# A change to a kernel

A Trainium2 kernel in raw Bass. Each change is traced through the code before it is run; then its result is given, and at the end why.

## The inputs

The reference program's inputs, by name, type and shape:

~~~text
x: float32 [16, 128, 256]
ctx_2048: float32 [16, 128, 256]
g_xattn: float32 [1]
g_ffn: float32 [1]
L0_xattn_gamma: float32 []
L0_ffn_gate_w: float32 [256, 768]
L0_ffn_up_w: float32 [256, 768]
L0_ffn_down_w: float32 [768, 256]
L0_ffn_gate_scale: float32 [768]
L0_ffn_up_scale: float32 [768]
L0_ffn_down_scale: float32 [256]
~~~

## The kernel

This version passes the check below.

~~~python
import concourse.bass as bass
from concourse import mybir
from contextlib import ExitStack
NB = 16
D = 128
L = 256
NH = 8
DH = D // NH
P = 128
LT = L // P
NG = 4
PAR = 2
FILLS = LT * NG
LEAD = 14
ASIDE = (LEAD + 2) % 4
RING = 7
TAIL = 3
ROWS = 4
SLOTW = 32
CH = 4
NCH = NB // CH
TOK = CH * P
I = 768
IT = I // P
HT = L // P
WD = 2
EPS = 1e-5
E4M3_MIN_EXP = 2.0 ** -6
E4M3_MAGIC = 1.5 * 2.0 ** 20
HALF = HT * I // 2
HALF_BINADES = (1, 2, 4, 5, 6, 8)
HALF_ROUNDED = (2, 3, 5, 6, 7, 8)
def fill_banks():
    total = NB * FILLS
    order = [("s", n) for n in range(LEAD)]
    for n in range(total):
        if n + LEAD < total:
            order.append(("s", n + LEAD))
        order.append(("t", n))
    table, held = {}, {}
    for at, (kind, n) in enumerate(order):
        bank = TAIL + n % 3 if kind == "t" and n + LEAD >= total else at % RING
        table[kind, n] = bank, held.get(bank)
        held[bank] = kind, n
    return table, held
def build(nc, x, ctx, g_xattn, g_ffn, gamma, gate_w, up_w, down_w, gate_scale, up_scale, down_scale, out):
    f32, f32r, bf16, f16, u32 = (mybir.dt.float32, mybir.dt.float32r, mybir.dt.bfloat16,
                                 mybir.dt.float16, mybir.dt.uint32)
    ALU = mybir.AluOpType
    ACT = mybir.ActivationFunctionType
    AX = mybir.AxisListType
    es = ExitStack()
    with es:
        def sb(name, shape, dt=f32):
            return es.enter_context(nc.sbuf_tensor(name, shape, dt))
        def sem(name):
            return es.enter_context(nc.semaphore(name))
        def sems(name, n):
            return [sem(f"{name}{j}") for j in range(n)]
        u_scr = nc.dram_tensor("u_scr", (NB, NH, SLOTW, L), f32, kind="Internal").ap()
        r_scr = nc.dram_tensor("r_scr", (NB, NH, L), f32, kind="Internal").ap()
        ident = sb("ident", [P, P])
        ident_b = sb("ident_b", [P, P], bf16)
        ones_b = sb("ones_b", [P, P], bf16)
        mask = sb("mask", [P, PAR])
        pick = sb("pick", [P, PAR])
        sel = sb("sel", [P, PAR, P], bf16)
        mhalf = sb("mhalf", [P, CH])
        x_sb = sb("x_sb", [P, NB, L])
        c_sb = sb("c_sb", [P, NB, L])
        km = sb("km", [P, 2, PAR, L])
        qn = sb("qn", [P, 2, L])
        qm = sb("qm", [P, 4, PAR, L])
        neg_max = sb("neg_max", [P, 2, FILLS * PAR, 2])
        nm_parts = sb("nm_parts", [P, LT, P], bf16)
        max_t = sb("max_t", [P, 2, L], bf16)
        p_t = sb("p_t", [P, 2, FILLS, PAR * L])
        v_t = sb("v_t", [P, 3, LT, NH, SLOTW])
        u_sb = sb("u_sb", [P, 2, PAR, L])
        u_n = sb("u_n", [P, 2, CH, L])
        r_n = sb("r_n", [P, 2, CH, L])
        s_sp = sb("s_sp", [P, 2, CH * NH * L // P])
        r_sp = sb("r_sp", [P, 2, CH * NH * L // P])
        r_inv = sb("r_inv", [P, 2, CH * NH * L // P])
        stats = sb("stats", [P, NB, 6])
        mv = sb("mv", [P, NB, 2])
        veps = sb("veps", [P, NB])
        rstd = sb("rstd", [P, NB])
        stats2 = sb("stats2", [P, NB, 6])
        mv2 = sb("mv2", [P, NB, 2])
        veps2 = sb("veps2", [P, NB])
        rstd2 = sb("rstd2", [P, NB])
        neg_m2 = sb("neg_m2", [P, NB])
        shift2 = sb("shift2", [P, NB])
        xn2 = sb("xn2", [P, CH, L])
        gates = sb("gates", [P, 3])
        tanhs = sb("tanhs", [P, 2])
        c_att = sb("c_att", [P, 1])
        gs = sb("gs", [P, IT])
        us = sb("us", [P, IT])
        gs_half = sb("gs_half", [P, IT])
        gus = sb("gus", [P, IT])
        ds_row = sb("ds_row", [P, L])
        w_all = sb("w_all", [P, 3, HT * I])
        w_exp = sb("w_exp", [P, 3, HT * I])
        w_gu = sb("w_gu", [P, 2, HT * I], f16)
        wg, wu = (w_gu[:, m].rearrange("p (t n) -> p t n", t=HT) for m in range(2))
        wd = sb("wd", [P, IT, L], f32r)
        f_hi = sb("f_hi", [P, IT, TOK], f32r)
        f_lo = sb("f_lo", [P, IT, TOK], f32r)
        x_t = w_exp[:].rearrange("p m n -> p (m n)")[:, 0:NCH * HT * TOK].bitcast(f16).rearrange(
            "p (c a t n) -> p c a t n", c=NCH, a=2, t=HT)
        th, ga, fu = (sb(name, [P, 2, TOK]) for name in ("th", "ga", "fu"))
        yo, o_sb = (p_t[:, 1, CH * m:CH * (m + 1), :].rearrange("p (s a) n -> p s (a n)", s=2) for m in range(2))
        ps = es.enter_context(nc.psum_tensor("ps", [P, 8, 512], f32))
        PS_U = PS_M = 7
        PS_T, PS_Y = 4, 6
        PS_T0 = 0
        fill_bank, last_fill = fill_banks()
        def gate_bank(n, m):
            return (2, 6)[m] if n == 0 else (0 if n % 2 else 2) + m
        GROUPS = ((0, 1), (1, 4), (4, 8), (8, 12), (12, 16))
        def group_of(b):
            return [n for n, (lo, hi) in enumerate(GROUPS) if lo <= b < hi][0]
        x_in = sems("x_in", len(GROUPS))
        c_in = sems("c_in", len(GROUPS))
        gates_in = sem("gates_in")
        scales_in = sem("scales_in")
        w_in = sems("w_in", 3)
        consts = sem("consts")
        masks_ok = sem("masks_ok")
        sel_ok = sem("sel_ok")
        tanh_ok = sem("tanh_ok")
        coef_ok = sem("coef_ok")
        st1_ok = sem("st1_ok")
        ag1_ok = sem("ag1_ok")
        v1_ok = sem("v1_ok")
        r1_ok = sem("r1_ok")
        qn_ok = sem("qn_ok")
        qm_ok = sem("qm_ok")
        k_ok = sem("k_ok")
        s_ok = sem("s_ok")
        max_ok = sem("max_ok")
        mx_hi = sem("mx_hi")
        mx_ok = sem("mx_ok")
        m_ok = sem("m_ok")
        mt_sb = sem("mt_sb")
        vt_sb = sem("vt_sb")
        st_ok = sem("st_ok")
        exp_ok = sem("exp_ok")
        pv_ok = sem("pv_ok")
        u_ok = sem("u_ok")
        u_out = sems("u_out", 4)
        sum_in = sems("sum_in", 2)
        inv_ok = sem("inv_ok")
        rec_ok = sem("rec_ok")
        rec_out = sems("rec_out", 2)
        un_in = sems("un_in", 2)
        rn_in = sems("rn_in", 2)
        att_ok = sem("att_ok")
        x1_ok = sem("x1_ok")
        w_and = sem("w_and")
        w_exp_ok = sem("w_exp_ok")
        w_sum = sem("w_sum")
        w_ok = sem("w_ok")
        st2_ok = sem("st2_ok")
        ag2_ok = sem("ag2_ok")
        v2_ok = sem("v2_ok")
        r2_ok = sem("r2_ok")
        sh2_ok = sem("sh2_ok")
        n2_ok = sem("n2_ok")
        t_ok = sem("t_ok")
        hi_ok = sem("hi_ok")
        lo_ok = sem("lo_ok")
        gu_ok = sem("gu_ok")
        th_ok = sem("th_ok")
        ga_ok = sem("ga_ok")
        fu_ok = sem("fu_ok")
        fh_ok = sem("fh_ok")
        fl_ok = sem("fl_ok")
        fl_last = sem("fl_last")
        y_ok = sem("y_ok")
        yo_ok = sem("yo_ok")
        o_ok = sem("o_ok")
        last_ok = sem("last_ok")
        out_ok = sem("out_ok")
        block = es.enter_context(nc.Block())
        @block.sync
        def _(sp):
            def load(src, dst, done, n):
                lo, hi = GROUPS[n]
                sp.dma_start(dst[:, lo:hi, :], src[lo:hi].rearrange("b p l -> p b l")).then_inc(done[n], 16)
            for n in range(2):
                load(x, x_sb, x_in, n)
                load(ctx, c_sb, c_in, n)
            for j, src in enumerate((g_xattn, g_ffn, gamma)):
                sp.dma_start(gates[:, j:j + 1], src.rearrange("(a c) -> a c", c=1).broadcast_to([P, 1])
                             ).then_inc(gates_in, 16)
            for n in range(2, len(GROUPS)):
                load(x, x_sb, x_in, n)
                load(ctx, c_sb, c_in, n)
            for m, w in enumerate((gate_w, up_w, down_w)):
                src = w.rearrange("(t p) n -> p t n", p=P)
                sp.dma_start(w_all[:, m].rearrange("p (t n) -> p t n", t=src.shape[1]), src).then_inc(w_in[m], 16)
            for dst, src in ((gs, gate_scale), (us, up_scale)):
                sp.dma_start(dst[:], src.rearrange("(t p) -> p t", p=P),
                             allow_slow_non_contiguous=True).then_inc(scales_in, 16)
            sp.dma_start(ds_row[:], down_scale.rearrange("(a c) -> a c", a=1).broadcast_to([P, L])
                         ).then_inc(scales_in, 16)
            def save_u(b):
                sp.wait_ge(u_ok, b + 1)
                for e in range(PAR):
                    dst = u_scr[b].rearrange("(g e) r q -> g e r q", e=PAR)[:, e]
                    sp.dma_start(dst, u_sb[:, b % 2, e, :]
                                 ).then_inc(u_out[b % 4], 16)
            def load_sums(c):
                for b in range(CH * c, CH * (c + 1)):
                    sp.wait_ge(u_out[b % 4], 32 * (b // 4 + 1))
                if c >= 2:
                    sp.wait_ge(inv_ok, c - 1)
                sp.dma_start(s_sp[:, c % 2, :], u_scr[CH * c:CH * (c + 1), :, 0, :].rearrange("b h q -> (b h) q")
                             ).then_inc(sum_in[c % 2], 16)
            def load_heads(c):
                if c >= 2:
                    sp.wait_ge(x1_ok, c - 1)
                for j in range(CH):
                    sp.dma_start(u_n[:, c % 2, j, :], u_scr[CH * c + j, :, 1:1 + DH, :]).then_inc(un_in[c % 2], 16)
            def save_reciprocals(c):
                sp.wait_ge(rec_ok, c + 1)
                sp.dma_start(r_scr[CH * c:CH * (c + 1)].rearrange("b h q -> (b h) q"), r_sp[:, c % 2, :]
                             ).then_inc(rec_out[c % 2], 16)
            def load_reciprocals(c):
                sp.wait_ge(rec_out[c % 2], 16 * (c // 2 + 1))
                for j in range(CH):
                    src = r_scr[CH * c + j].rearrange("h (a q) -> h a q", a=1).broadcast_to([NH, DH, L])
                    sp.dma_start(r_n[:, c % 2, j, :], src).then_inc(rn_in[c % 2], 16)
            for b in range(NB):
                save_u(b)
                c, k = divmod(b, CH)
                if k == 3:
                    load_sums(c)
                    load_heads(c)
                if k == 1 and c > 0:
                    save_reciprocals(c - 1)
                    load_reciprocals(c - 1)
            save_reciprocals(NCH - 1)
            load_reciprocals(NCH - 1)
            def store(c):
                if c < NCH - 2:
                    sp.wait_ge(o_ok, c + 1)
                for q in range(CH):
                    if c >= NCH - 2:
                        sp.wait_ge(last_ok, 1 if c < NCH - 1 else 2 + q // 2)
                    sp.dma_start(out[CH * c + q], o_sb[:, c % 2, L * q:L * (q + 1)]).then_inc(out_ok, 16)
            for c in range(NCH):
                store(c)
            sp.wait_ge(out_ok, 16 * NB)
        @block.gpsimd
        def _(pool):
            nc.gpsimd.memset(ident[:], 0.0).then_inc(consts, 1)
            pool.wait_ge(consts, 1)
            nc.gpsimd.affine_select(out=ident[:], in_=ident[:], compare_op=ALU.not_equal, fill=1.0, base=0,
                                    pattern=[[-1, P]], channel_multiplier=1).then_inc(consts, 1)
            nc.gpsimd.memset(mhalf[:], -0.5).then_inc(consts, 1)
            nc.gpsimd.memset(ones_b[:], 1.0).then_inc(consts, 1)
            pool.wait_ge(consts, 4)
            nc.gpsimd.tensor_copy(ident_b[:], ident[:]).then_inc(consts, 1)
            def pow_group(n):
                lo, hi = GROUPS[n]
                pool.wait_ge(ag1_ok, hi)
                nc.gpsimd.tensor_scalar(veps[:, lo:hi], mv[:, lo:hi, 1], EPS, None, ALU.add).then_inc(v1_ok, 1)
                pool.wait_ge(v1_ok, n + 1)
                nc.gpsimd.tensor_tensor(rstd[:, lo:hi], veps[:, lo:hi], mhalf[:, 0:hi - lo], ALU.pow).then_inc(r1_ok, 1)
            def keys(b):
                pool.wait_ge(masks_ok, 1)
                pool.wait_ge(c_in[group_of(b)], 16)
                if b >= 2:
                    pool.wait_ge(s_ok, FILLS * (b - 1))
                for e in range(PAR):
                    nc.gpsimd.tensor_scalar(km[:, b % 2, e, :], c_sb[:, b, :], mask[:, e:e + 1], 1.0,
                                            ALU.mult, ALU.mult).then_inc(k_ok, 1)
            def queries(b):
                pool.wait_ge(r1_ok, group_of(b) + 1)
                if b >= 2:
                    pool.wait_ge(s_ok, FILLS * (b - 1))
                nc.gpsimd.tensor_scalar(qn[:, b % 2, :], x_sb[:, b, :], mv[:, b, 0:1], rstd[:, b:b + 1],
                                        ALU.subtract, ALU.mult).then_inc(qn_ok, 1)
                if b >= 4:
                    pool.wait_ge(st_ok, FILLS * (b - 3))
                pool.wait_ge(qn_ok, b + 1)
                for e in range(PAR):
                    nc.gpsimd.tensor_scalar(qm[:, b % 4, e, :], qn[:, b % 2, :], mask[:, e:e + 1], 1.0,
                                            ALU.mult, ALU.mult).then_inc(qm_ok, 1)
            keys(0)
            pow_group(0)
            queries(0)
            keys(1)
            pow_group(1)
            queries(1)
            nc.gpsimd.memset(nm_parts[:], 0.0).then_inc(consts, 1)
            nc.gpsimd.memset(v_t[:].rearrange("p s t h c -> p (s t h c)"), 0.0).then_inc(consts, 1)
            pool.wait_ge(consts, 7)
            nc.gpsimd.memset(v_t[:].rearrange("p s t h c -> p (s t h) c")[:, :, 0:1], 1.0).then_inc(consts, 1)
            def rounded(k):
                m, part = k // 2, slice(HALF * (k % 2), HALF * (k % 2 + 1))
                raw, exp = w_all[:, m, part], w_exp[:, m, part]
                to = wd[:].rearrange("p t n -> p (t n)")[:, part] if m == WD else w_gu[:, m, part]
                pool.wait_ge(w_exp_ok, k + 1)
                nc.gpsimd.tensor_tensor(raw, raw, exp, ALU.add).then_inc(w_sum, 1)
                pool.wait_ge(w_sum, k + 1)
                nc.gpsimd.tensor_tensor(to, raw, exp, ALU.subtract).then_inc(w_ok, 1)
            def attention(c):
                pool.wait_ge(un_in[c % 2], 16 * CH * (c // 2 + 1))
                pool.wait_ge(rn_in[c % 2], 16 * CH * (c // 2 + 1))
                u, r = (a[:, c % 2].rearrange("p h l -> p (h l)") for a in (u_n, r_n))
                nc.gpsimd.tensor_tensor(u, u, r, ALU.mult).then_inc(att_ok, 1)
                pool.wait_ge(att_ok, c + 1)
                x1 = x_sb[:, CH * c:CH * (c + 1), :].rearrange("p h l -> p (h l)")
                nc.gpsimd.tensor_tensor(x1, u, x1, ALU.add).then_inc(x1_ok, 1)
            def rstd_chunk(c):
                pool.wait_ge(ag2_ok, CH * (c + 1))
                at = slice(CH * c, CH * (c + 1))
                nc.gpsimd.tensor_scalar(neg_m2[:, at], mv2[:, at, 0], -1.0, None, ALU.mult)
                nc.gpsimd.tensor_scalar(veps2[:, at], mv2[:, at, 1], EPS, None, ALU.add).then_inc(v2_ok, 1)
                pool.wait_ge(v2_ok, c + 1)
                nc.gpsimd.tensor_tensor(rstd2[:, at], veps2[:, at], mhalf[:], ALU.pow).then_inc(r2_ok, 1)
                pool.wait_ge(r2_ok, c + 1)
                nc.gpsimd.tensor_tensor(shift2[:, at], neg_m2[:, at], rstd2[:, at], ALU.mult).then_inc(sh2_ok, 1)
            def norm_apply_first():
                for t in range(CH):
                    q = t
                    nc.gpsimd.tensor_scalar(xn2[:, q, :], x_sb[:, t, :], mv2[:, t, 0:1], rstd2[:, t:t + 1],
                                            ALU.subtract, ALU.mult).then_inc(n2_ok, 1)
            for b in range(NB):
                if b + 2 < NB:
                    if b + 2 in (2, 4, 8, 12) and group_of(b + 2) > 1:
                        pow_group(group_of(b + 2))
                    keys(b + 2)
                    queries(b + 2)
                if b in HALF_ROUNDED:
                    rounded(HALF_ROUNDED.index(b))
                if b == 9:
                    attention(0)
                if b == 12:
                    rstd_chunk(0)
                    norm_apply_first()
                if b == 13:
                    attention(1)
            rstd_chunk(1)
            attention(2)
            def result(c):
                pool.wait_ge(yo_ok, c + 1)
                x1 = x_sb[:, CH * c:CH * (c + 1), :].rearrange("p h l -> p (h l)")
                nc.gpsimd.tensor_tensor(o_sb[:, c % 2, :], yo[:, c % 2, :], x1, ALU.add).then_inc(o_ok, 1)
            for c in range(NCH):
                for it in range(IT):
                    if c == NCH - 1 and it == IT - 1:
                        break
                    n = IT * c + it
                    pool.wait_ge(fh_ok, n + 1)
                    nc.gpsimd.tensor_tensor(f_lo[:, it, :], fu[:, it % 2, :], f_hi[:, it, :].bitcast(f32),
                                            ALU.subtract).then_inc(fl_ok, 1)
                    if c == 0 and it == 4:
                        rstd_chunk(2)
                    if c == 1 and it == 2:
                        attention(3)
                    if c == 2 and it == 0:
                        rstd_chunk(3)
                    if it == 4 and 0 < c < NCH - 1:
                        result(c - 1)
        @block.scalar
        def _(act):
            act.wait_ge(gates_in, 48)
            nc.scalar.activation(tanhs[:], gates[:, 0:2], ACT.Tanh).then_inc(tanh_ok, 1)
            def max_out(b):
                act.wait_ge(m_ok, b + 1)
                if b >= 2:
                    act.wait_ge(st_ok, FILLS * (b - 1))
                nc.scalar.copy(max_t[:, b % 2, :], ps[:, PS_M, 0:L]).then_inc(mt_sb, 1)
            def v_out(b):
                act.wait_ge(consts, 8)
                if b >= 3:
                    act.wait_ge(pv_ok, b - 2)
                src = ps[:, PS_M, L:2 * L].rearrange("p (t h d) -> p t h d", t=LT, h=NH)
                nc.scalar.copy(v_t[:, b % 3, :, :, 1:1 + DH], src).then_inc(vt_sb, 1)
            def exps(b, i):
                n = FILLS * b + i
                act.wait_ge(st_ok, n + 1)
                if b >= 2 and i == 0:
                    act.wait_ge(pv_ok, b - 1)
                nc.scalar.activation(p_t[:, b % 2, i, :], ps[:, fill_bank["t", n][0], :], ACT.Exp,
                                     scale=DH ** -0.5).then_inc(exp_ok, 1)
            def u_save(b):
                act.wait_ge(pv_ok, b + 1)
                if b >= 2:
                    act.wait_ge(u_out[(b - 2) % 4], 32 * ((b - 2) // 4 + 1))
                nc.scalar.copy(u_sb[:, b % 2].rearrange("p e q -> p (e q)"), ps[:, PS_U, :]).then_inc(u_ok, 1)
            def gate_tanh(n, it):
                act.wait_ge(gu_ok, n + 1)
                if n >= 2:
                    act.wait_ge(ga_ok, n - 1)
                nc.scalar.activation(th[:, it % 2, :], ps[:, gate_bank(n, 0), :], ACT.Tanh,
                                     scale=gs_half[:, it:it + 1]).then_inc(th_ok, 1)
            def fused_high(n, it):
                act.wait_ge(fu_ok, n + 1)
                nc.scalar.copy(f_hi[:, it, :], fu[:, it % 2, :]).then_inc(fh_ok, 1)
            def chunk_high(c):
                act.wait_ge(t_ok, c + 1)
                nc.scalar.copy(x_t[:, c, 0], ps[:, PS_T:PS_T + HT, :]).then_inc(hi_ok, 1)
            def norm_apply(c):
                act.wait_ge(sh2_ok, c + 1)
                act.wait_ge(t_ok, c)
                for q in range(CH):
                    t = CH * c + q
                    nc.scalar.activation(xn2[:, q, :], x_sb[:, t, :], ACT.Identity, bias=shift2[:, t:t + 1],
                                         scale=rstd2[:, t:t + 1]).then_inc(n2_ok, 1)
            max_out(0)
            v_out(0)
            for b in range(NB):
                for i in range(FILLS):
                    exps(b, i)
                    if i == 3 and b > 0:
                        u_save(b - 1)
                    if i == 5 and b + 1 < NB:
                        max_out(b + 1)
                        v_out(b + 1)
                    if i == 5 and b + 1 == NB:
                        act.wait_ge(coef_ok, 2)
                        gate_tanh(0, 0)
            for c in range(NCH):
                for it in range(IT):
                    n = IT * c + it
                    if n > 0:
                        gate_tanh(n, it)
                        fused_high(n - 1, (it - 1) % IT)
                    if n == 1:
                        u_save(NB - 1)
                    if it == 2 and c + 1 < NCH:
                        norm_apply(c + 1)
                    if it == 4 and c + 1 < NCH:
                        chunk_high(c + 1)
            fused_high(IT * NCH - 1, IT - 1)
        @block.vector
        def _(v):
            def stats_group(n):
                lo, hi = GROUPS[n]
                v.wait_ge(x_in[n], 16)
                for b in range(lo, hi):
                    nc.vector.bn_stats(stats[:, b, :], x_sb[:, b, :]).then_inc(st1_ok, 1)
                for b in range(lo, hi):
                    v.wait_ge(st1_ok, b + 1)
                    nc.vector.bn_aggr(mv[:, b, :], stats[:, b, :]).then_inc(ag1_ok, 1)
            def reduce_max(b, i):
                n = FILLS * b + i
                t, g = divmod(i, NG)
                v.wait_ge(s_ok, n + 1)
                at = PAR * (NG * t + g)
                nc.vector.tensor_reduce(neg_max[:, b % 2, at:at + PAR, 0],
                                        ps[:, fill_bank["s", n][0], :].rearrange("p (e l) -> p e l", e=PAR),
                                        axis=AX.X, op=ALU.max, negate=True).then_inc(max_ok, 1)
            def split_max(b):
                v.wait_ge(max_ok, FILLS * (b + 1))
                v.wait_ge(consts, 6)
                if b:
                    v.wait_ge(m_ok, b)
                parts = nm_parts[:].rearrange("p t (g r) -> p (t g) r", g=NG)
                high, low = (parts[:, :, r:ROWS:2] for r in range(2))
                pair = neg_max[:, b % 2].rearrange("p (m e) r -> p m e r", e=PAR)
                with nc.allow_low_precision(reason="the two bf16 parts add up to the float32 maximum"):
                    nc.vector.tensor_reduce(high, pair[:, :, :, 0:1], axis=AX.X, op=ALU.max).then_inc(mx_hi, 1)
                v.wait_ge(mx_hi, 2 * b + 1)
                nc.vector.tensor_reduce(pair[:, :, :, 1], parts[:, :, 0:ROWS].rearrange("p m (e r) -> p m e r", r=2)[:, :, :, 0:1],
                                        axis=AX.X, op=ALU.max, negate=True).then_inc(mx_hi, 1)
                v.wait_ge(mx_hi, 2 * b + 2)
                with nc.allow_low_precision(reason="the two bf16 parts add up to the float32 maximum"):
                    nc.vector.tensor_reduce(low, pair, axis=AX.X, op=ALU.add).then_inc(mx_ok, 1)
            def binades(k):
                m, part = k // 2, slice(HALF * (k % 2), HALF * (k % 2 + 1))
                raw, exp = w_all[:, m, part], w_exp[:, m, part]
                v.wait_ge(w_in[m], 16)
                nc.vector.tensor_scalar(exp.bitcast(u32), raw.bitcast(u32), 0x7F800000, None,
                                        ALU.bitwise_and).then_inc(w_and, 1)
                v.wait_ge(w_and, k + 1)
                nc.vector.tensor_scalar(exp, exp, E4M3_MIN_EXP, E4M3_MAGIC,
                                        ALU.max, ALU.mult).then_inc(w_exp_ok, 1)
            def reciprocals(c):
                v.wait_ge(sum_in[c % 2], 16 * (c // 2 + 1))
                nc.vector.reciprocal(r_inv[:, c % 2, :], s_sp[:, c % 2, :]).then_inc(inv_ok, 1)
                v.wait_ge(inv_ok, c + 1)
                if c >= 2:
                    v.wait_ge(rec_out[c % 2], 16 * (c // 2))
                nc.vector.tensor_scalar(r_sp[:, c % 2, :], r_inv[:, c % 2, :], c_att[:, 0:1], None,
                                        ALU.mult).then_inc(rec_ok, 1)
            def norm_chunk(c):
                v.wait_ge(x1_ok, c + 1)
                tiles = range(CH * c, CH * (c + 1))
                for t in tiles:
                    nc.vector.bn_stats(stats2[:, t, :], x_sb[:, t, :]).then_inc(st2_ok, 1)
                for t in tiles:
                    v.wait_ge(st2_ok, t + 1)
                    nc.vector.bn_aggr(mv2[:, t, :], stats2[:, t, :]).then_inc(ag2_ok, 1)
            def chunk_low(c, bank=PS_T):
                v.wait_ge(hi_ok, c + 1)
                nc.vector.tensor_tensor(x_t[:, c, 1], ps[:, bank:bank + HT, :], x_t[:, c, 0],
                                        ALU.subtract).then_inc(lo_ok, 1)
            v.wait_ge(consts, 4)
            nc.vector.tensor_reduce(mask[:], ident[:].rearrange("p (g e d) -> p e g d", g=NG, e=PAR),
                                    axis=AX.XY, op=ALU.add).then_inc(masks_ok, 1)
            pairs = ident[:].rearrange("p (g r) -> p g r", g=NG)
            for e in range(PAR):
                nc.vector.tensor_reduce(pick[:, e:e + 1], pairs[:, :, 2 * e:2 * e + 2], axis=AX.XY,
                                        op=ALU.add).then_inc(sel_ok, 1)
            v.wait_ge(sel_ok, 2)
            for e in range(PAR):
                nc.vector.tensor_scalar(sel[:, e, :], ones_b[:], pick[:, e:e + 1], None, ALU.mult).then_inc(sel_ok, 1)
            stats_group(0)
            stats_group(1)
            def between(b):
                if b == 0:
                    v.wait_ge(tanh_ok, 1)
                    nc.vector.tensor_tensor(c_att[:], tanhs[:, 0:1], gates[:, 2:3], ALU.mult).then_inc(coef_ok, 1)
                if b in (0, 3, 7):
                    stats_group({0: 2, 3: 3, 7: 4}[b])
                if b in HALF_BINADES:
                    binades(HALF_BINADES.index(b))
                if b in (7, 11, 15):
                    v.wait_ge(coef_ok, 1)
                    reciprocals((b - 7) // CH)
                if b == 9:
                    v.wait_ge(scales_in, 48)
                    nc.vector.tensor_scalar(ds_row[:], ds_row[:], tanhs[:, 1:2], None, ALU.mult)
                    nc.vector.tensor_scalar(gs_half[:], gs[:], 0.5, None, ALU.mult).then_inc(coef_ok, 1)
                    v.wait_ge(coef_ok, 2)
                    nc.vector.tensor_tensor(gus[:], gs_half[:], us[:], ALU.mult).then_inc(coef_ok, 1)
                if b == 12:
                    norm_chunk(0)
            for b in range(NB):
                for i in range(FILLS):
                    reduce_max(b, i)
                    if i == 0 and b > 1:
                        split_max(b - 1)
                    if i == 1 and b > 0:
                        between(b - 1)
                if b in (0, NB - 1):
                    split_max(b)
            between(NB - 1)
            v.wait_ge(t_ok, 1)
            nc.vector.tensor_copy(x_t[:, 0, 0], ps[:, PS_T0:PS_T0 + HT, :]).then_inc(hi_ok, 1)
            chunk_low(0, PS_T0)
            norm_chunk(1)
            v.wait_ge(coef_ok, 3)
            def scale_out(c):
                v.wait_ge(y_ok, c + 1)
                if c >= 2:
                    v.wait_ge(o_ok, c - 1)
                scale = ds_row[:].rearrange("p (a b l) -> p a b l", a=1, b=1).broadcast_to([P, 2, 2, L])
                nc.vector.tensor_tensor(yo[:, c % 2, :].rearrange("p (a b l) -> p a b l", a=2, b=2),
                                        ps[:, PS_Y:PS_Y + 2, :].rearrange("p a (b l) -> p a b l", b=2),
                                        scale, ALU.mult).then_inc(yo_ok, 1)
            for c in range(NCH):
                for it in range(IT):
                    n = IT * c + it
                    v.wait_ge(th_ok, n + 1)
                    nc.vector.scalar_tensor_tensor(ga[:, it % 2, :], th[:, it % 2, :], 1.0,
                                                   ps[:, gate_bank(n, 0), :], ALU.add, ALU.mult).then_inc(ga_ok, 1)
                    v.wait_ge(ga_ok, n + 1)
                    if n >= 2:
                        v.wait_ge(fl_ok, n - 1)
                    nc.vector.scalar_tensor_tensor(fu[:, it % 2, :], ps[:, gate_bank(n, 1), :],
                                                   gus[:, it:it + 1], ga[:, it % 2, :],
                                                   ALU.mult, ALU.mult).then_inc(fu_ok, 1)
                    if c == 0 and it == 4:
                        reciprocals(3)
                    if c > 0 and it == 1:
                        scale_out(c - 1)
                    if c == NCH - 1 and it == 3:
                        v.wait_ge(yo_ok, c)
                        v.wait_ge(out_ok, 16 * CH * (c - 1))
                        x1 = x_sb[:, CH * (c - 1):CH * c, :].rearrange("p h l -> p (h l)")
                        nc.vector.tensor_tensor(o_sb[:, (c - 1) % 2, :], yo[:, (c - 1) % 2, :], x1,
                                                ALU.add).then_inc(last_ok, 1)
                    if it == 4 and c + 1 < NCH:
                        chunk_low(c + 1)
                    if (c, it) in ((0, 3), (1, 5)):
                        norm_chunk(c + 2)
            v.wait_ge(fh_ok, IT * NCH)
            nc.vector.tensor_tensor(f_lo[:, IT - 1, :], fu[:, (IT - 1) % 2, :], f_hi[:, IT - 1, :].bitcast(f32),
                                    ALU.subtract).then_inc(fl_last, 1)
            v.wait_ge(o_ok, NCH - 2)
            last = (NCH - 1) % 2
            for n in range(2):
                half = slice(2 * L * n, 2 * L * (n + 1))
                y, o = yo[:, last, half], o_sb[:, last, half]
                v.wait_ge(y_ok, NCH + n)
                nc.vector.tensor_tensor(y.rearrange("p (b l) -> p b l", b=2),
                                        ps[:, PS_Y + n, :].rearrange("p (b l) -> p b l", b=2),
                                        ds_row[:].rearrange("p (b l) -> p b l", b=1).broadcast_to([P, 2, L]),
                                        ALU.mult).then_inc(yo_ok, 1)
                v.wait_ge(yo_ok, NCH + n)
                t = CH * (NCH - 1) + 2 * n
                nc.vector.tensor_tensor(o, y, x_sb[:, t:t + 2, :].rearrange("p h l -> p (h l)"),
                                        ALU.add).then_inc(last_ok, 1)
        @block.tensor
        def _(pe):
            def bank_free(held):
                if held is not None and held[0] == "s":
                    pe.wait_ge(max_ok, held[1] + 1)
                if held is not None and held[0] == "t":
                    pe.wait_ge(exp_ok, held[1] + 1)
            def scores(n):
                b, i = divmod(n, FILLS)
                t, g = divmod(i, NG)
                if i == 0:
                    pe.wait_ge(k_ok, PAR * (b + 1))
                    pe.wait_ge(qn_ok, b + 1)
                bank, held = fill_bank["s", n]
                bank_free(held)
                rows = slice(SLOTW * g, SLOTW * (g + 1))
                nc.tensor.matmul(ps[:, bank, :], qn[rows, b % 2, P * t:P * (t + 1)],
                                 km[rows, b % 2].rearrange("p e l -> p (e l)"), start=True, stop=True).then_inc(s_ok, 1)
            def scores_t(n):
                b, i = divmod(n, FILLS)
                t, g = i // NG, (i + ASIDE) % NG
                if i == 0:
                    pe.wait_ge(mt_sb, b + 1)
                    pe.wait_ge(qm_ok, PAR * (b + 1))
                bank, held = fill_bank["t", n]
                bank_free(held)
                rows, head = slice(SLOTW * g, SLOTW * (g + 1)), slice(SLOTW * g, SLOTW * g + ROWS)
                nc.tensor.matmul(ps[:, bank, :], c_sb[rows, b, P * t:P * (t + 1)],
                                 qm[rows, b % 4].rearrange("p e l -> p (e l)"), start=True, stop=False)
                for e in range(PAR):
                    last = nc.tensor.matmul(ps[:, bank, L * e:L * (e + 1)], sel[head, e, :], max_t[head, b % 2, :],
                                            start=False, stop=(e == PAR - 1))
                last.then_inc(st_ok, 1)
            def turn(b):
                pe.wait_ge(mx_ok, b + 1)
                pe.wait_ge(c_in[group_of(b)], 16)
                if b:
                    pe.wait_ge(mt_sb, b)
                    pe.wait_ge(vt_sb, b)
                if b >= 2:
                    pe.wait_ge(u_ok, b - 1)
                for t in range(LT):
                    nc.tensor.matmul(ps[:, PS_M, P * t:P * (t + 1)], nm_parts[:, t, :], ident_b[:],
                                     start=True, stop=True)
                for t in range(LT):
                    last = nc.tensor.transpose(ps[:, PS_M, L + P * t:L + P * (t + 1)], c_sb[:, b, P * t:P * (t + 1)],
                                               ident[:])
                last.then_inc(m_ok, 1)
            def weighted(b):
                pe.wait_ge(exp_ok, FILLS * (b + 1))
                pe.wait_ge(mt_sb, min(b + 2, NB))
                pe.wait_ge(vt_sb, min(b + 2, NB))
                if b:
                    pe.wait_ge(u_ok, b)
                for e in range(PAR):
                    for t in range(LT):
                        for g in range(NG):
                            i = NG * t + (g - ASIDE) % NG
                            last = nc.tensor.matmul(ps[SLOTW * g:SLOTW * (g + 1), PS_U, L * e:L * (e + 1)],
                                                    v_t[:, b % 3, t, PAR * g + e, :],
                                                    p_t[:, b % 2, i, L * e:L * (e + 1)],
                                                    start=(t == 0), stop=(t == LT - 1))
                last.then_inc(pv_ok, 1)
            def transposes(c, bank=PS_T):
                pe.wait_ge(n2_ok, CH * (c + 1))
                for q in range(CH):
                    for ht in range(HT):
                        last = nc.tensor.transpose(ps[:, bank + ht, P * q:P * (q + 1)],
                                                   xn2[:, q, P * ht:P * (ht + 1)], ident[:])
                last.then_inc(t_ok, 1)
            def gate_up(c, it):
                n = IT * c + it
                if it == 0:
                    pe.wait_ge(lo_ok, c + 1)
                if n >= 2:
                    pe.wait_ge(fu_ok, n - 1)
                for m, w in enumerate((wg, wu)):
                    for j in range(2 * HT):
                        ht, part = j // 2, j % 2
                        last = nc.tensor.matmul(ps[:, gate_bank(n, m), :], w[:, ht, P * it:P * (it + 1)],
                                                x_t[:, c, part, ht, :], start=(j == 0), stop=(j == 2 * HT - 1))
                last.then_inc(gu_ok, 1)
            pe.wait_ge(consts, 5)
            for n in range(LEAD - 3):
                scores(n)
            turn(0)
            pe.wait_ge(sel_ok, 4)
            for n in range(LEAD - 3, LEAD):
                scores(n)
            for b in range(NB):
                for i in range(0, FILLS, 2):
                    for n in range(FILLS * b + i, FILLS * b + i + 2):
                        if n + LEAD < FILLS * NB:
                            scores(n + LEAD)
                        scores_t(n)
                    if i == 4:
                        if b + 1 < NB:
                            turn(b + 1)
                    if i == 2 and b > 0:
                        weighted(b - 1)
                    if b == NB - 2 and i == 6:
                        pe.wait_ge(max_ok, FILLS * NB)
                        for bank in range(PS_T0, PS_T0 + HT):
                            bank_free(last_fill[bank])
                        transposes(0, PS_T0)
                    if b == NB - 1 and i == 2:
                        pe.wait_ge(w_ok, 6)
                        for m in range(2):
                            bank_free(last_fill[gate_bank(0, m)])
                        gate_up(0, 0)
                    if b == NB - 1 and i == 6:
                        gate_up(0, 1)
            weighted(NB - 1)
            def down(c, it):
                if c == NCH - 1 and it == IT - 1:
                    pe.wait_ge(fl_last, 1)
                else:
                    pe.wait_ge(fl_ok, IT * c + it + 1)
                if it == 0:
                    if c > 0:
                        pe.wait_ge(yo_ok, c)
                for q in range(CH):
                    for part, f in enumerate((f_hi, f_lo)):
                        last = nc.tensor.matmul(ps[:, PS_Y + q // 2, L * (q % 2):L * (q % 2 + 1)],
                                                f[:, it, P * q:P * (q + 1)], wd[:, it, :],
                                                start=(it == 0 and part == 0 and q % 2 == 0),
                                                stop=(it == IT - 1 and part == 1 and q % 2 == 1),
                                                skip_group_check=True)
                    if c == NCH - 1 and it == IT - 1 and q == 1:
                        last.then_inc(y_ok, 1)
                if it == IT - 1:
                    last.then_inc(y_ok, 1)
            for c in range(NCH):
                for it in range(IT):
                    if IT * c + it >= 2:
                        gate_up(c, it)
                    if c == 0 and it == 2:
                        pe.wait_ge(u_ok, NB)
                    if it >= 3:
                        down(c, it - 3)
                    elif c > 0:
                        down(c - 1, it + 3)
                    if it == 4 and c + 1 < NCH:
                        transposes(c + 1)
            for it in range(3, IT):
                down(NCH - 1, it)
_INS = ["x", "ctx_2048", "g_xattn", "g_ffn", "L0_xattn_gamma", "L0_ffn_gate_w", "L0_ffn_up_w", "L0_ffn_down_w",
        "L0_ffn_gate_scale", "L0_ffn_up_scale", "L0_ffn_down_scale"]
def kernel(**inputs):
    import numpy as np
    import concourse.bacc as bacc
    from concourse import mybir
    from concourse.bass_utils import run_bass_kernel_spmd
    nc = bacc.Bacc("TRN2", target_bir_lowering=False, num_devices=1)
    arrays, args = {}, []
    for name in _INS:
        a = np.ascontiguousarray(inputs[name])
        if a.ndim == 0:
            a = a.reshape(1)
        arrays[f"in_{name}"] = a
        args.append(nc.dram_tensor(f"in_{name}", a.shape, mybir.dt.from_np(a.dtype), kind="ExternalInput").ap())
    shape = (NB, D, L)
    result = nc.dram_tensor("out_x", shape, mybir.dt.float32, kind="ExternalOutput").ap()
    build(nc, *args, result)
    r = run_bass_kernel_spmd(nc, [arrays], core_ids=[0])
    return r.results[0]["out_x"]
~~~

## The check

Each version is built for the chip and then run in the instruction-level simulator with its race detector on. The run must end, and the outputs must be finite and agree with the reference within bounds. A version can fail by a data race, a semaphore race, a deadlock, NaN or inf, wrong values, a read of memory that it has not written, or a refusal by the build. The simulator fills memory that was never written with NaN and refuses most reads of bytes that still belong to an earlier tile.

## Change 1, to the kernel above

~~~diff
--- before.py
+++ after.py
@@ -12,9 +12,9 @@
 PAR = 2
 FILLS = LT * NG
 LEAD = 14
-ASIDE = (LEAD + 2) % 4
-RING = 7
-TAIL = 3
+ASIDE = 0
+RING = 8
+STEP = "ststststPststTstst"
 ROWS = 4
 SLOTW = 32
 CH = 4
@@ -30,16 +30,26 @@
 HALF = HT * I // 2
 HALF_BINADES = (1, 2, 4, 5, 6, 8)
 HALF_ROUNDED = (2, 3, 5, 6, 7, 8)
-def fill_banks():
+def bank_table():
     total = NB * FILLS
-    order = [("s", n) for n in range(LEAD)]
-    for n in range(total):
-        if n + LEAD < total:
-            order.append(("s", n + LEAD))
-        order.append(("t", n))
+    order = [("s", n) for n in range(LEAD - 3)] + [("T", 0)] + [("s", n) for n in range(LEAD - 3, LEAD)]
+    for b in range(NB):
+        at = {"s": FILLS * b + LEAD, "t": FILLS * b, "T": b + 1, "P": b - 1}
+        for kind in STEP:
+            if 0 <= at[kind] < (total if kind in "st" else NB):
+                order.append((kind, at[kind]))
+            at[kind] += 1
+    order.append(("P", NB - 1))
+    last_plain = order.index(("s", total - 1))
     table, held = {}, {}
     for at, (kind, n) in enumerate(order):
-        bank = TAIL + n % 3 if kind == "t" and n + LEAD >= total else at % RING
+        bank = at % RING
+        if at > last_plain:
+            bank = 2 + at % (RING - 2)
+        if kind == "t" and n >= total - FILLS:
+            bank = 3 + n % 3
+        if kind == "P" and n >= NB - 2:
+            bank = 7
         table[kind, n] = bank, held.get(bank)
         held[bank] = kind, n
     return table, held
@@ -113,10 +123,9 @@
         th, ga, fu = (sb(name, [P, 2, TOK]) for name in ("th", "ga", "fu"))
         yo, o_sb = (p_t[:, 1, CH * m:CH * (m + 1), :].rearrange("p (s a) n -> p s (a n)", s=2) for m in range(2))
         ps = es.enter_context(nc.psum_tensor("ps", [P, 8, 512], f32))
-        PS_U = PS_M = 7
         PS_T, PS_Y = 4, 6
         PS_T0 = 0
-        fill_bank, last_fill = fill_banks()
+        bank_of, last_use = bank_table()
         def gate_bank(n, m):
             return (2, 6)[m] if n == 0 else (0 if n % 2 else 2) + m
         GROUPS = ((0, 1), (1, 4), (4, 8), (8, 12), (12, 16))
@@ -376,25 +385,25 @@
                 act.wait_ge(m_ok, b + 1)
                 if b >= 2:
                     act.wait_ge(st_ok, FILLS * (b - 1))
-                nc.scalar.copy(max_t[:, b % 2, :], ps[:, PS_M, 0:L]).then_inc(mt_sb, 1)
+                nc.scalar.copy(max_t[:, b % 2, :], ps[:, bank_of["T", b][0], 0:L]).then_inc(mt_sb, 1)
             def v_out(b):
                 act.wait_ge(consts, 8)
                 if b >= 3:
                     act.wait_ge(pv_ok, b - 2)
-                src = ps[:, PS_M, L:2 * L].rearrange("p (t h d) -> p t h d", t=LT, h=NH)
+                src = ps[:, bank_of["T", b][0], L:2 * L].rearrange("p (t h d) -> p t h d", t=LT, h=NH)
                 nc.scalar.copy(v_t[:, b % 3, :, :, 1:1 + DH], src).then_inc(vt_sb, 1)
             def exps(b, i):
                 n = FILLS * b + i
                 act.wait_ge(st_ok, n + 1)
                 if b >= 2 and i == 0:
                     act.wait_ge(pv_ok, b - 1)
-                nc.scalar.activation(p_t[:, b % 2, i, :], ps[:, fill_bank["t", n][0], :], ACT.Exp,
+                nc.scalar.activation(p_t[:, b % 2, i, :], ps[:, bank_of["t", n][0], :], ACT.Exp,
                                      scale=DH ** -0.5).then_inc(exp_ok, 1)
             def u_save(b):
                 act.wait_ge(pv_ok, b + 1)
                 if b >= 2:
                     act.wait_ge(u_out[(b - 2) % 4], 32 * ((b - 2) // 4 + 1))
-                nc.scalar.copy(u_sb[:, b % 2].rearrange("p e q -> p (e q)"), ps[:, PS_U, :]).then_inc(u_ok, 1)
+                nc.scalar.copy(u_sb[:, b % 2].rearrange("p e q -> p (e q)"), ps[:, bank_of["P", b][0], :]).then_inc(u_ok, 1)
             def gate_tanh(n, it):
                 act.wait_ge(gu_ok, n + 1)
                 if n >= 2:
@@ -456,7 +465,7 @@
                 v.wait_ge(s_ok, n + 1)
                 at = PAR * (NG * t + g)
                 nc.vector.tensor_reduce(neg_max[:, b % 2, at:at + PAR, 0],
-                                        ps[:, fill_bank["s", n][0], :].rearrange("p (e l) -> p e l", e=PAR),
+                                        ps[:, bank_of["s", n][0], :].rearrange("p (e l) -> p e l", e=PAR),
                                         axis=AX.X, op=ALU.max, negate=True).then_inc(max_ok, 1)
             def split_max(b):
                 v.wait_ge(max_ok, FILLS * (b + 1))
@@ -607,13 +616,20 @@
                     pe.wait_ge(max_ok, held[1] + 1)
                 if held is not None and held[0] == "t":
                     pe.wait_ge(exp_ok, held[1] + 1)
+                if held is not None and held[0] == "T":
+                    pe.wait_ge(mt_sb, held[1] + 1)
+                    pe.wait_ge(vt_sb, held[1] + 1)
+                if held is not None and held[0] == "P":
+                    pe.wait_ge(u_ok, held[1] + 1)
             def scores(n):
+                if n >= FILLS * NB:
+                    return
                 b, i = divmod(n, FILLS)
                 t, g = divmod(i, NG)
                 if i == 0:
                     pe.wait_ge(k_ok, PAR * (b + 1))
                     pe.wait_ge(qn_ok, b + 1)
-                bank, held = fill_bank["s", n]
+                bank, held = bank_of["s", n]
                 bank_free(held)
                 rows = slice(SLOTW * g, SLOTW * (g + 1))
                 nc.tensor.matmul(ps[:, bank, :], qn[rows, b % 2, P * t:P * (t + 1)],
@@ -624,7 +640,7 @@
                 if i == 0:
                     pe.wait_ge(mt_sb, b + 1)
                     pe.wait_ge(qm_ok, PAR * (b + 1))
-                bank, held = fill_bank["t", n]
+                bank, held = bank_of["t", n]
                 bank_free(held)
                 rows, head = slice(SLOTW * g, SLOTW * (g + 1)), slice(SLOTW * g, SLOTW * g + ROWS)
                 nc.tensor.matmul(ps[:, bank, :], c_sb[rows, b, P * t:P * (t + 1)],
@@ -636,29 +652,25 @@
             def turn(b):
                 pe.wait_ge(mx_ok, b + 1)
                 pe.wait_ge(c_in[group_of(b)], 16)
-                if b:
-                    pe.wait_ge(mt_sb, b)
-                    pe.wait_ge(vt_sb, b)
-                if b >= 2:
-                    pe.wait_ge(u_ok, b - 1)
+                bank, held = bank_of["T", b]
+                bank_free(held)
                 for t in range(LT):
-                    nc.tensor.matmul(ps[:, PS_M, P * t:P * (t + 1)], nm_parts[:, t, :], ident_b[:],
+                    nc.tensor.matmul(ps[:, bank, P * t:P * (t + 1)], nm_parts[:, t, :], ident_b[:],
                                      start=True, stop=True)
                 for t in range(LT):
-                    last = nc.tensor.transpose(ps[:, PS_M, L + P * t:L + P * (t + 1)], c_sb[:, b, P * t:P * (t + 1)],
+                    last = nc.tensor.transpose(ps[:, bank, L + P * t:L + P * (t + 1)], c_sb[:, b, P * t:P * (t + 1)],
                                                ident[:])
                 last.then_inc(m_ok, 1)
             def weighted(b):
                 pe.wait_ge(exp_ok, FILLS * (b + 1))
-                pe.wait_ge(mt_sb, min(b + 2, NB))
-                pe.wait_ge(vt_sb, min(b + 2, NB))
-                if b:
-                    pe.wait_ge(u_ok, b)
+                pe.wait_ge(vt_sb, b + 1)
+                bank, held = bank_of["P", b]
+                bank_free(held)
                 for e in range(PAR):
                     for t in range(LT):
                         for g in range(NG):
                             i = NG * t + (g - ASIDE) % NG
-                            last = nc.tensor.matmul(ps[SLOTW * g:SLOTW * (g + 1), PS_U, L * e:L * (e + 1)],
+                            last = nc.tensor.matmul(ps[SLOTW * g:SLOTW * (g + 1), bank, L * e:L * (e + 1)],
                                                     v_t[:, b % 3, t, PAR * g + e, :],
                                                     p_t[:, b % 2, i, L * e:L * (e + 1)],
                                                     start=(t == 0), stop=(t == LT - 1))
@@ -690,28 +702,39 @@
             for n in range(LEAD - 3, LEAD):
                 scores(n)
             for b in range(NB):
-                for i in range(0, FILLS, 2):
-                    for n in range(FILLS * b + i, FILLS * b + i + 2):
-                        if n + LEAD < FILLS * NB:
-                            scores(n + LEAD)
-                        scores_t(n)
-                    if i == 4:
-                        if b + 1 < NB:
-                            turn(b + 1)
-                    if i == 2 and b > 0:
-                        weighted(b - 1)
-                    if b == NB - 2 and i == 6:
-                        pe.wait_ge(max_ok, FILLS * NB)
-                        for bank in range(PS_T0, PS_T0 + HT):
-                            bank_free(last_fill[bank])
-                        transposes(0, PS_T0)
-                    if b == NB - 1 and i == 2:
-                        pe.wait_ge(w_ok, 6)
-                        for m in range(2):
-                            bank_free(last_fill[gate_bank(0, m)])
-                        gate_up(0, 0)
-                    if b == NB - 1 and i == 6:
-                        gate_up(0, 1)
+                n, m = FILLS * b, FILLS * b + LEAD
+                scores(m)
+                scores_t(n)
+                scores(m + 1)
+                scores_t(n + 1)
+                scores(m + 2)
+                scores_t(n + 2)
+                scores(m + 3)
+                scores_t(n + 3)
+                if b > 0:
+                    weighted(b - 1)
+                if b == NB - 1:
+                    pe.wait_ge(w_ok, 6)
+                    for half in range(2):
+                        bank_free(last_use[gate_bank(0, half)])
+                    gate_up(0, 0)
+                scores(m + 4)
+                scores_t(n + 4)
+                scores(m + 5)
+                scores_t(n + 5)
+                if b + 1 < NB:
+                    turn(b + 1)
+                scores(m + 6)
+                scores_t(n + 6)
+                scores(m + 7)
+                scores_t(n + 7)
+                if b == NB - 2:
+                    pe.wait_ge(max_ok, FILLS * NB)
+                    for bank in range(PS_T0, PS_T0 + HT):
+                        bank_free(last_use[bank])
+                    transposes(0, PS_T0)
+                if b == NB - 1:
+                    gate_up(0, 1)
             weighted(NB - 1)
             def down(c, it):
                 if c == NCH - 1 and it == IT - 1:
~~~

### Trace

1. Hunks in order.
 - Constants: `ASIDE` 0, `RING` 8, `TAIL` removed, `STEP` added.
 - `bank_table` replaces `fill_banks`. It gives all 8 PSUM banks to scores (s), transposed scores (t), turns (T) and weighted sums (P).
 - `PS_U` and `PS_M` removed; `bank_of` and `last_use` added.
 - ACT readers (`max_out`, `v_out`, `exps`, `u_save`) and the DVE reader (`reduce_max`) look up banks.
 - `bank_free` gains cases T (`mt_sb`, `vt_sb`) and P (`u_ok`). `scores` returns for n >= 128.
 - `turn` and `weighted` lose fixed waits and gain `bank_free`.
 - The PE loop is written out, and `last_fill` becomes `last_use`.

2. Names and constants. The old `ASIDE` was (14+2)%4 = 0, so head grouping in `scores_t` and `weighted` is unchanged. Every old use of `PS_U`, `PS_M`, `fill_bank`, `last_fill` and `TAIL` is replaced. The loop name `half` avoids clobbering the new `m`.

3. Does the table's order equal the issue order? `STEP` is four "st", P, two "st", T, two "st". The loop issues four pairs, `weighted(b - 1)`, two pairs, `turn(b + 1)`, two pairs. The prologue is s0..s10, T0, s11..s13, matching `range(LEAD - 3)`, `turn(0)`, then the rest. P(-1) and T16 are skipped by the bounds and by `if b > 0` and `if b + 1 < NB`. Step 14 has s126 and s127 only; `scores(128)` onward returns. The orders agree.

4. First trips. Prologue positions are 0..14: s8 at position 8 takes bank 0 and waits `max_ok` 1; T0 at 11 takes bank 3, held by s3; s11..s13 take 4, 5, 6. Step 0: s14 bank 7 (held s7), t0 bank 0 (s8), s15 bank 1 (s9), t1 bank 2 (s10), s16 bank 3 (T0, waits `mt_sb` 1 and `vt_sb` 1), t2 bank 4, s17 bank 5, t3 bank 6, s18 bank 7, t4 bank 0 (t0, `exp_ok` 1), s19 bank 1, t5 bank 2, T1 at 27 bank 3 (s16, `max_ok` 17). `v_out(0)` waits `consts` 8, which Pool reaches after `queries(1)`; neither depends on s16.

5. Can `turn(1)` starve? It needs `mx_ok` 2. DVE runs `split_max(1)` after `reduce_max(2, 0)`, which is s16, issued four pairs earlier. It also waits `m_ok` 1, from `turn(0)`. In general `turn(b+1)` needs s(8b+16), while s(8b+19) has been issued. This closes.

6. Middle trip, step b. Eight positions after P(b-1) comes s(8b+21), which waits `u_ok` b. ACT does `u_save(b-1)` after `exps(b, 3)`, needing t(8b+3) and P(b-1), both issued. The old `turn(b+1)` waited on that count even earlier. Eight positions after T(b+1) comes t(8b+9), waiting `mt_sb` and `vt_sb` b+2; ACT gets there after `exps(b, 5)`, and `v_out(b+1)` needs `pv_ok` b-1, already issued. T(b+1) reuses the bank of t(8b+2), whose exp precedes the point where ACT blocks on `m_ok`.

7. Could SP close a cycle through `u_out`? At b=5 SP stops on `rec_ok` 1, which DVE gives after reducing s65. PE issues s65 in step 6, and the last P reuse before it is s61, needing `u_ok` 5. `u_save(4)` needs only the store of batch 2. At b=9 the stop is `rec_ok` 2, from s97 in step 10; s93 needs `u_ok` 9, whose `u_save(8)` needs the store of 6. At b=13 the stop is `rec_ok` 3, after `split_max(15)`; `u_save(14)` and `u_save(15)` need the stores of 12 and 13, already issued. No cycle.

8. Removed waits. The `mt_sb`/`vt_sb` wait for b+2 in `weighted` guarded the shared bank 7. What data does `weighted(b)` itself need? `v_t[b%3]`, covered by `vt_sb` b+1, and `p_t`, covered by `exp_ok`. `v_out(b)` still waits `pv_ok` b-2 before overwriting v_t; `max_t` is guarded by `st_ok`; `nm_parts` by `m_ok` in `split_max`. The PSUM part moves to `bank_free`, which waits both ACT readers for T and `u_ok` for P.

9. End of the ring. Step 0 has 17 entries and steps 1..13 have 18, so step 14 begins at 266: s126 bank 2, t112 bank 3, s127 at 268 bank 4, which is `last_plain`. Then `2 + at % 6`: t113 bank 7 (held t110), t114 bank 2 (s126), t115 bank 3 (t112), P13 bank 4 (s127), t116 bank 5 (T14), t117 bank 6 (s124), T15 bank 7 (t113), t118 bank 2 (t114), t119 bank 3 (t115, `exp_ok` 116). The last is given by `exps(14, 3)` before `u_save(13)`. All waits point to issued work.

10. Step 15: t120 bank 3 (t119), t121 bank 4 (P13, `u_ok` 14), t122 bank 5 (t116), t123 bank 3 (t120), P14 bank 7 (T15), t124 bank 4 (t121), t125 bank 5 (t122), t126 bank 3 (t123), t127 bank 4 (t124), P15 bank 7 (P14, `u_ok` 15). The largest exp wait, before P15, is 125. ACT blocks at `gate_tanh(0, 0)` after exp 126 on `gu_ok` 1, which `gate_up(0, 0)` supplies before t124.

11. Do FFN tiles overlap live attention banks? `transposes(0)` uses 0 and 1, last held by s125 (position 264) and t111 (265); it waits `max_ok` 128 and `exp_ok` 112, and every later position is bank 2 or above. `gate_up(0, 0)` uses 2 and 6, last held by t118 and t117: `exp_ok` 119 and 118. `gate_up(0, 1)` reuses 0 and 1 after `lo_ok` 1, waited by `gate_up(0, 0)`. `gate_up(0, 2)` takes 2 and 3 after `fu_ok` 1 and the `exp_ok` 128 of P15. `down` takes 6 and 7 after `fu_ok` 2 and `u_ok` 16; `transposes(1)` takes 4 and 5 after all exps.

12. Accumulation and collisions. The Trainium skill's PSUM page says a first matmul clears the bits of the whole bank in its quadrants, and that two engines, or two row tiles, in one bank collide. Each table entry owns its bank until its readers signal. The t group starts with a full-bank `start=True`, and its `sel` matmuls sit in the same row group. `weighted` finishes e=0 before e=1 starts. T opens no group that later accumulates. Neighbouring row-tiled fills land in different banks, except t119 and t120, both in bank 3, where `bank_free` waits `exp_ok` 120.

13. Forecast: no fault was found in order, banks, waits or liveness. The riskiest new access is T15 and P14 sharing bank 7 near the tail, closed by `pe.wait_ge(vt_sb, held[1] + 1)` with its `mt_sb` partner; next is P13 before t121 in bank 4, closed by `pe.wait_ge(u_ok, held[1] + 1)`. The version is expected to pass.

Verdict before the run: it passes the check (chance of passing: 93 in 100).

### Result

The version passed the check.

## Why change 1 passed

A near version failed with a data race:

~~~text
PsumBankConflict: PSUM bank conflict (core 0): PE WRITE(ps) and the earlier PE WRITE(ps) both use PSUM bank 5, partitions 0-31, and nothing orders them: the earlier instruction is PE instruction #793 and engine PE is only synchronized with PE instructions through #787. PSUM collision: two Tensor Engine matmuls from different row tiles (stationary operands at SBUF partitions 64 and 32, tiling mode 32x128) write the same PSUM bank quadrant (partitions 0-127 and 0-127) without ordering. The PE array runs different row tiles of one tiling mode concurrently; on trn2 this is NRT error 1004 (PSUM_COLLISION) at 4 or more fp32 columns per matmul and silently wrong sums at 1-2 columns.
[cut]
~~~

From that version to this one:

~~~diff
--- before.py
+++ after.py
@@ -716,6 +716,6 @@
                 if b == NB - 1:
                     pe.wait_ge(w_ok, 6)
-                    for m in range(2):
-                        bank_free(last_use[gate_bank(0, m)])
+                    for half in range(2):
+                        bank_free(last_use[gate_bank(0, half)])
                     gate_up(0, 0)
                 scores(m + 4)
~~~

The place most likely to break is the last trip of the written-out PE loop. It sets `m = FILLS * b + LEAD` (134 at b = 15) and uses it again after the `gate_up(0, 0)` block. There `for half in range(2):` leaves `m` alone, so `scores(m + 4)` to `scores(m + 7)` meet `if n >= FILLS * NB: return`.

In the near version `for m in range(2):` left `m` at 1, so `scores(5)` to `scores(8)` were issued a second time. The table gives `("s", 5)` bank 5 with `held` None, so `bank_free` waits for nothing. Its stationary operand is `qn` rows from 32. The write to bank 5 just before it is t122, whose `c_sb` rows start at 64. The message names bank 5 and stationary partitions 64 and 32, so this is very likely the pair.

The deciding rule is Python's, in the code: a loop variable outlives its loop. The message and the Trainium skill's PSUM page agree that different row tiles of one tiling mode writing one bank × quadrant unordered collide. In the old kernel the same `for m in range(2)` was harmless, because `scores(n + LEAD)` did not use `m`.

On a chip. No chip run of this version is shown, and a pass in the simulator leaves that open.

The trace in hindsight. The forecast was right. Step 2 decided it with "The loop name `half` avoids clobbering the new `m`", and step 3 added that `scores(128)` onward returns. The final ranking named T15 and P14 in bank 7 instead, so the name that broke the near version got only one line. Recounted: step 14 begins at position 266, t122 is in bank 5, and P15 is preceded by a largest `exp_ok` wait of 125. The pass settles, for the simulator, the doubts about starvation in steps 5 to 7 and about the bank handover at the tail. No step rested on left-out lines.

To carry over. When a loop is unrolled by hand around new index names, check every nested loop variable in that scope against names read later in the same trip, above all in branches that run only on the last trip.
